# A change to a kernel

A Trainium2 kernel in raw Bass. Each change is traced through the code before it is run; then its result is given, and at the end why.

## The inputs

From the reference program:

~~~python
kernel_name = 'mk_gnn_preln_d1_gnn_r8_7c8c53'
_drawn_inputs = setup_inputs
def setup_inputs(seed: int=0):
    np.random.seed(seed)
    _w = jnp.asarray
    def _rec_inputs():
        import jax
        import jax.numpy as jnp
        _gk = jax.random.key(seed)
        x = -0.0005121 + 1.001 * jax.random.normal(jax.random.fold_in(_gk, 1), (6250, 64), jnp.float32)
        src = jax.random.randint(jax.random.fold_in(_gk, 2), (200000,), 0, 6250, jnp.int32)
        dst = jnp.minimum((6250 * jax.random.uniform(jax.random.fold_in(_gk, 3), (200000,)) ** 2.0).astype(jnp.int32), 49999)
        _o = jnp.argsort(dst, stable=True)
        src = src[_o]
        dst = dst[_o]
        edge_attr_64 = 0.000189758 + 1.00013 * jax.random.normal(jax.random.fold_in(_gk, 12), (200000, 64), jnp.float32)
        return (x, src, dst, edge_attr_64)
    x, src, dst, edge_attr_64 = _rec_inputs()
    def _L0_gnn_setup():
        import jax, jax.numpy as jnp
        import numpy as np
        N_NODES = 6250
        N_EDGES = 100000
        D_NODE = 64
        HID = 64
        N_TGT = 64
        def _init_linear(key, fan_in, fan_out):
            kw, kb = jax.random.split(key)
            bound = 1.0 / np.sqrt(fan_in)
            W = jax.random.uniform(kw, (fan_in, fan_out), minval=-bound, maxval=bound, dtype=jnp.float32)
            b = jax.random.uniform(kb, (fan_out,), minval=-bound, maxval=bound, dtype=jnp.float32)
            return (W, b)
        key = jax.random.key(seed)
        ks = jax.random.split(key, 8)
        x = jax.random.normal(ks[0], (N_NODES, D_NODE), dtype=jnp.float32)
        edge_index = jax.random.randint(ks[1], (2, N_EDGES), 0, N_NODES, dtype=jnp.int64)
        edge_attr = jax.random.normal(ks[2], (N_EDGES, HID), dtype=jnp.float32)
        u = jax.random.normal(ks[3], (1, 16), dtype=jnp.float32)
        batch = jnp.zeros((N_NODES,), dtype=jnp.int64)
        W1a, b1a = _init_linear(ks[4], D_NODE + HID, HID)
        W1b, b1b = _init_linear(ks[5], HID, HID)
        W2a, b2a = _init_linear(ks[6], D_NODE + HID, HID)
        W2b, b2b = _init_linear(ks[7], HID, N_TGT)
        return {'x': x, 'edge_index': edge_index, 'edge_attr': edge_attr, 'u': u, 'batch': batch, 'W1a': W1a, 'b1a': b1a, 'W1b': W1b, 'b1b': b1b, 'W2a': W2a, 'b2a': b2a, 'W2b': W2b, 'b2b': b2b}
    _L0_gnn_all = _L0_gnn_setup()
    _L0_gnn_in = {k: v for k, v in _L0_gnn_all.items() if k in ('u', 'W1a', 'b1a', 'W1b', 'b1b', 'W2a', 'b2a', 'W2b', 'b2b')}
    del _L0_gnn_all
    return {'x': x, 'src': src, 'dst': dst, 'edge_attr_64': edge_attr_64, 'L0_gnn_u': _L0_gnn_in['u'], 'L0_gnn_W1a': _L0_gnn_in['W1a'], 'L0_gnn_b1a': _L0_gnn_in['b1a'], 'L0_gnn_W1b': _L0_gnn_in['W1b'], 'L0_gnn_b1b': _L0_gnn_in['b1b'], 'L0_gnn_W2a': _L0_gnn_in['W2a'], 'L0_gnn_b2a': _L0_gnn_in['b2a'], 'L0_gnn_W2b': _L0_gnn_in['W2b'], 'L0_gnn_b2b': _L0_gnn_in['b2b']}
def setup_inputs(seed=0):
    import zlib
    import numpy as np
    out = dict(_drawn_inputs(seed))
    spreads = {}
    factors = {'edge_attr_64': 8.0,
     'L0_gnn_W1a': 6.748,
     'L0_gnn_b1a': 8.0,
     'L0_gnn_W1b': 2.915,
     'L0_gnn_b1b': 5.064,
     'L0_gnn_b2a': 5.473}
    for name, (base, spread) in spreads.items():
        noise = np.random.default_rng([zlib.crc32(name.encode()), seed]).standard_normal(out[name].shape)
        drawn = base * np.exp(spread * noise) if base else spread * noise
        out[name] = jnp.asarray(drawn.astype(out[name].dtype))
    for name, factor in factors.items():
        out[name] = (out[name] * factor).astype(out[name].dtype)
    return out
~~~

## The kernel

This version passes the check below. Parts that the changes do not touch are left out, as marked.

~~~python
import concourse.bass as bass
from concourse import mybir
from contextlib import ExitStack
N_NODES, D, N_EDGES = 6250, 64, 200000
# ... lines 5 to 18 stand in the diff
NODES = NT * P
# ... lines 20 to 43 stand in the diff
        def pb(name, shape, dt=f32):
            return ctx.enter_context(nc.psum_tensor(name, shape, dt))
        def sem(name):
            return ctx.enter_context(nc.semaphore(name))
        p_table = nc.dram_tensor("p_table", [NODES, D], f32).ap()
        digits = nc.dram_tensor("digits", [4, EDGES], bf16).ap()
        bases = nc.dram_tensor("bases", [1, ALL], i32).ap()
        sums = [nc.dram_tensor(f"sums{k}", [NODES, W], f32).ap() for k in range(TABLES)]
        ident = sb("ident", [P, P])
        upto = sb("upto", [P, P])
        spread = sb("spread", [4, 2, P], bf16)
        wts = sb("wts", [P, WCOLS])
# ... lines 56 to 61 stand in the diff
        xc = sb("xc", [P, NT, D])
        stat = sb("stat", [P, 3, NT])
# ... lines 64 to 93 stand in the diff
        gidx = sb("gidx", [P, RING, TPG], i32)
        grow = sb("grow", [P, RING, TPG, D])
# ... lines 96 to 98 left out
        sidx = sb("sidx", [P, RING, TPG], i32)
        rr = sb("rr", [P, 2, TPG, W])
        vv = sb("vv", [P, RING, TPG, W])
        srcs_ps = [pb(f"srcs_ps{b}", [P, 512]) for b in range(2)]
        dsts_ps = [pb(f"dsts_ps{b}", [P, 512]) for b in range(2)]
        z_ps = [pb(f"z_ps{b}", [P, 512]) for b in range(2)]
        c_ps = [pb(f"c_ps{b}", [P, 512]) for b in range(2)]
        (x_in, w_in, src_in, dst_in, rows_in0, rows_in1, digits_out, bases_out, base_in, base_row_in, ptab_out,
# ... lines 107 to 117 stand in the diff
            sem(n) for n in ("h_ready", "ht_raw", "ht_ready", "ht_kept", "p_raw", "p_ready"))
        et_in, wp_in, dig_in, gathered = ([sem(f"{n}{s}") for s in range(RING)] for n in ("et_in", "wp_in", "dig_in", "gathered"))
        scattered = [sem(f"scattered{k}") for k in range(TABLES)]
        ids_ready, onehot_ready, same_ready, z_ready, zsum_ready, gidx_ready, relu_ready, comb_ready, rows_ready, groups_ended, rank_ready = (
            sem(n) for n in ("ids_ready", "onehot_ready", "same_ready", "z_ready", "zsum_ready", "gidx_ready", "relu_ready",
# ... lines 123 to 159 stand in the diff
                    for s in range(RING):
                        g = i * RING + s
                        sp.wait_ge(z_ready, done(g + 1))
                        load(s, g + RING)
                        sp.dma_start(et[0:D, s, :], e_t[:, bass.ds((g + RING) * GE, GE)]).then_inc(et_in[s], 16)
# ... lines 165 to 180 stand in the diff
                nc.gpsimd.memset(upto[:], 1.0).then_inc(consts_ready, 1)
                nc.gpsimd.iota(trash_i[:], pattern=[[0, 1]], base=TRASH, channel_multiplier=1).then_inc(consts_ready, 1)
                nc.gpsimd.iota(wlane_i[:], pattern=[[0, 1]], base=1 - D, channel_multiplier=1).then_inc(consts_ready, 1)
                nc.gpsimd.memset(spread[:], 0.0).then_inc(consts_ready, 1)
                pool.wait_ge(consts_ready, 5)
                nc.gpsimd.affine_select(out=ident[:], in_=ident[:], compare_op=ALU.not_equal, fill=1.0, base=0,
# ... lines 187 to 207 stand in the diff
                            out=grow[:, slot, k, :], out_offset=None, in_=p_table[:, :],
                            in_offset=bass.IndirectOffsetOnAxis(ap=gidx[:, slot, k:k + 1], axis=0),
# ... lines 210 to 220 stand in the diff
                            out_offset=bass.IndirectOffsetOnAxis(ap=sidx[:, slot, k:k + 1], axis=0),
# ... lines 222 to 296 stand in the diff
                    main(z_ready)
                with act.Else():
                    main(zsum_ready)
                def mlp(b, m):
                    act.wait_ge(at_raw, done(m + 1))
                    act.wait_ge(hid_raw, done(m - 1))
                    nc.scalar.activation(at_st[:, b, :], srcs_ps[b][0:W, :], ACT.Copy).then_inc(at_ready, 1)
                    act.wait_ge(hid_raw, done(m + 1))
                    act.wait_ge(res_raw, done(m - 1))
                    nc.scalar.activation(hid_st[0:D, b, :], z_ps[b][0:D, :], ACT.Relu).then_inc(hid_ready, 1)
                turns_of_two(act, mlp)
            @block.vector
            def _(dve):
                steps = [0]
                def step(ins):
# ... lines 312 to 324 stand in the diff
                mean = stat[:, 0, :].rearrange("p (t a) -> p t a", a=1).to_broadcast([P, NT, D])
                step(nc.vector.tensor_tensor(xc[:], xs[:], mean, ALU.subtract))
                step(nc.vector.tensor_tensor(sq, xc[:], xc[:], ALU.mult))
                nc.vector.tensor_reduce(stat[:, 1, :], sq, AX.X, ALU.add).then_inc(var_ready, 1)
                dve.wait_ge(std_ready, 1)
                step(nc.vector.reciprocal(stat[:, 0, :], stat[:, 2, :]))
                def norm(b, m):
# ... lines 332 to 363 stand in the diff
                step(nc.vector.tensor_scalar(basew[:], basew[:], 1.0, None, ALU.subtract))
                def compare(slot, g):
                    b = slot % 2
                    dve.wait_ge(ids_ready, done(g + 1))
                    dve.wait_ge(z_ready, done(g - RING + 1))
                    nc.vector.tensor_scalar(et[D:P, slot, :], dsts_ps[b][D:P, :], basew[D:P, bass.ds(g, 1)], None,
                                            ALU.is_equal).then_inc(onehot_ready, 1)
                    dve.wait_ge(comb_ready, done(g - 1))
                    for k in range(TPG):
                        ins = nc.vector.scalar_tensor_tensor(
# ... lines 374 to 376 left out
                    ins.then_inc(rank_ready, 1)
                    dve.wait_ge(rank_ready, (g * 2 + 1) + START)
                    nc.vector.scalar_tensor_tensor(out=pick[:, b, :], in0=rank[:, b, :], scalar=1.0,
                                                   in1=src_t[:, bass.ds(g * TPG, TPG)], op0=ALU.is_equal,
                                                   op1=ALU.mult).then_inc(rank_ready, 1)
                    dve.wait_ge(rank_ready, (g * 2 + 2) + START)
                    dve.wait_ge(groups_ended, done(g - RING + 1))
                    nc.vector.tensor_scalar(sidx[:, slot, :], pick[:, b, :], trash[:, 0:1], None, ALU.add).then_inc(same_ready, 1)
                def add(slot, turn, g):
                    b = slot % 2
# ... lines 387 to 417 stand in the diff
                    nc.vector.tensor_tensor(a_st[:, b, :, :], total[:, bass.ds(m * TPG, TPG), :], rcount, ALU.mult).then_inc(a_ready, 1)
                def result(b, m):
                    dve.wait_ge(res_raw, done(m + 1))
# ... lines 421 to 448 stand in the diff
                    t.then_inc(ht_raw, 1)
                def p_rows(b, m):
                    pe.wait_ge(ht_ready, done(m + 1))
                    pe.wait_ge(p_ready, done(m - 1))
                    for k in range(TPG):
# ... lines 454 to 472 stand in the diff
                def ids(slot, turn, g):
                    b = slot % 2
                    pe.wait_ge(dig_in[slot], (turn + 1) * 16)
                    pe.wait_ge(same_ready, done(g - 1))
                    nc.tensor.matmul(dsts_ps[b][:], spread[:, 1, :], dig[:, slot, :], start=True, stop=True)
                    nc.tensor.matmul(srcs_ps[b][:], spread[:, 0, :], dig[:, slot, :], start=True, stop=True).then_inc(ids_ready, 1)
                def z(slot, turn, g):
                    b = slot % 2
                    pe.wait_ge(et_in[slot], (turn + 1) * 16)
                    pe.wait_ge(wp_in[slot], (turn + 1) * 16)
                    pe.wait_ge(relu_ready, done(g - 1))
                    pe.wait_ge(onehot_ready, done(g + 1))
                    for k in range(TPG):
                        t = nc.tensor.matmul(z_ps[b][:, k * D:(k + 1) * D], et[:, slot, k * P:(k + 1) * P], wp[:, slot, :],
                                             start=True, stop=True)
                    t.then_inc(z_ready, 1)
                def combine(slot, g):
                    b = slot % 2
                    pe.wait_ge(same_ready, done(g + 1))
                    pe.wait_ge(relu_ready, done(g + 1))
                    pe.wait_ge(rows_ready, done(g - 1))
                    for k in range(TPG):
                        t = nc.tensor.matmul(c_ps[b][:, k * W:(k + 1) * W], same[:, b, k, :], rr[:, b, k, :],
                                             start=True, stop=True)
# ... lines 497 to 512 stand in the diff
                    pe.sem_inc(pe_past, 1)
                    for k in range(TPG):
                        t = nc.tensor.transpose(srcs_ps[b][0:W, k * P:(k + 1) * P], a_st[:, b, k, :], ident[:])
                    t.then_inc(at_raw, 1)
                def mlp(b, m):
                    pe.wait_ge(at_ready, done(m + 1))
                    pe.wait_ge(hid_ready, done(m - 1))
                    nc.tensor.matmul(z_ps[b][0:D, :], wts[0:W, C_W2A_TOP:C_W2A_TOP + D], ht[:, bass.ds(m * GE, GE)],
                                     start=True, stop=False)
                    nc.tensor.matmul(z_ps[b][0:D, :], wc[:], at_st[:, b, :], start=False, stop=True).then_inc(hid_raw, 1)
                    pe.wait_ge(hid_ready, done(m + 1))
                    pe.wait_ge(res_ready, done(m - 1))
                    for k in range(TPG):
# ... lines 526 to 532 stand in the diff
    import concourse.bacc as bacc
    from concourse.bass_utils import run_bass_kernel_spmd
    more = EDGES - N_EDGES
    e_t = np.pad(np.asarray(edge_attr_64), ((0, more), (0, 0))).T
    src_p = np.pad(np.asarray(src), (0, more), constant_values=PAD_NODE)
# ... lines 538 to 550 stand in the diff
    nc = bacc.Bacc("TRN2", target_bir_lowering=False, num_devices=1)
    args = [nc.dram_tensor(n, a.shape, mybir.dt.from_np(a.dtype), kind="ExternalInput").ap() for n, a in arrays.items()]
# ... lines 553 to 556 left out
~~~

## The check

Each version is built for the chip and then run in the instruction-level simulator with its race detector on. The run must end, and the outputs must be finite and agree with the reference within bounds. A version can fail by a data race, a semaphore race, a deadlock, NaN or inf, wrong values, a read of memory that it has not written, or a refusal by the build. The simulator fills memory that was never written with NaN and refuses most reads of bytes that still belong to an earlier tile. The race detector takes semaphore waits and drains, with what follows from them, as order. Queue order serves between TensorE's matmuls and transposes, except in the row-tile case below; on another engine it does not order a compute instruction's write after an earlier compute instruction's read, whatever the distance. It also counts as data races, when nothing orders them, two engines on one PSUM bank and 32-partition quadrant, reads included; two matmuls from different row tiles of one tiling mode into one bank and quadrant; and two Pool instructions in which different Q7 cores both read or both write the same 16 partitions, the cores being counted from each operand's start partition. A wait on an engine's compute instruction covers its earlier compute instructions. Most reads of SBUF or PSUM bytes last written under another tensor's name are refused, padding included.

## Change 1, to the kernel above

~~~diff
--- before.py
+++ after.py
@@ -5,14 +5,15 @@
 P = 128
 TPG = 4
 GE = P * TPG
-RING = 4
-TURNS = -(-N_EDGES // (GE * RING))
-GROUPS = TURNS * RING
-EXTRA = 8
-ALL = GROUPS + EXTRA
+RING = 6
+GROUPS = -(-N_EDGES // GE)
+TURNS = GROUPS // RING
+LEFT = GROUPS % RING
+ROWG = 4
+ROWP = -(-(GROUPS + RING) // ROWG)
+ALL = ROWP * ROWG
 EDGES = ALL * GE
 COLS = EDGES // P
-ROWP = ALL // RING
 NT = -(-N_NODES // P)
 NT += -NT % TPG
 NTURNS = NT // TPG
@@ -20,24 +21,25 @@
 W = D + 1
 PAD_NODE = N_NODES
 TRASH = N_NODES + 1
-REUSE = 1
-TABLES = TPG * REUSE
+TABLES = 6
+LAG = -(-TABLES // TPG)
 WIN = P - D
 START = RING + 1
 EPS = 1e-5
 C_W1A_TOP = 0
 C_W1A_BOT = C_W1A_TOP + D
-C_W1B_T = C_W1A_BOT + RING * D
+C_W1B_T = C_W1A_BOT + D
 C_W2A_TOP = C_W1B_T + W
 C_W2A_BOT = C_W2A_TOP + D
 C_W2B = C_W2A_BOT + D
 WCOLS = C_W2B + D
+CHUNKS = [(0, 1)] + [(m, m + 4) for m in range(1, NTURNS, 4)]
 def done(n):
     return n + START
 def gnn_kernel(nc, x, e_t, src_col, dst_col, src_row, dst_row, weights, out):
     f32, i32, bf16 = mybir.dt.float32, mybir.dt.int32, mybir.dt.bfloat16
     ALU, ACT, AX = mybir.AluOpType, mybir.ActivationFunctionType, mybir.AxisListType
-    assert TRASH + P <= NODES
+    assert TRASH + P <= NODES and RING * TPG % TABLES == 0 and RING % 2 == 0 and NTURNS % 4 == 1
     with ExitStack() as ctx:
         def sb(name, shape, dt=f32):
             return ctx.enter_context(nc.sbuf_tensor(name, shape, dt))
@@ -56,6 +58,7 @@
         wc = sb("wc", [W, D])
         trash_i = sb("trash_i", [P, 1], i32)
         trash = sb("trash", [P, 1])
+        untrash = sb("untrash", [P, 1])
         epsb = sb("epsb", [P, 1])
         ones = sb("ones", [ROWP, P])
         xs = sb("xs", [P, NT, D])
@@ -64,30 +67,27 @@
         h_st = sb("h_st", [P, 2, TPG, D])
         ht_st = sb("ht_st", [W, 2, GE])
         ht = sb("ht", [W, NODES])
-        tab = [sb(f"tab{k}", [P, NT * W]) for k in range(4)]
+        tab = [sb(f"tab{k}", [P, NT * W]) for k in range(TABLES)]
         a_st = sb("a_st", [P, 2, TPG, W])
         at_st = sb("at_st", [W, 2, GE])
-        hid_st = sb("hid_st", [W, 2, GE])
-        sq = tab[1][:, 0:NT * D].rearrange("p (t d) -> p t d", d=D)
+        hid_st = ht_st
+        sq = tab[5][:, 0:NT * D].rearrange("p (t d) -> p t d", d=D)
         srcf = sb("srcf", [P, COLS])
         src_t = sb("src_t", [P, COLS])
-        dsti = sb("dsti", [P, COLS], i32)
+        dsti = tab[5][:, 0:COLS].bitcast(i32)
         basew = sb("basew", [P, ALL])
         base_i = sb("base_i", [P, ALL], i32)
         wlane_i = sb("wlane_i", [P, 1], i32)
         wlane = sb("wlane", [P, 1])
-        glow = sb("glow", [ROWP, 2, RING])
-        glow_i = sb("glow_i", [ROWP, RING], i32)
-        wide = sb("wide", [ROWP, RING])
+        glow = sb("glow", [ROWP, 2, ROWG])
+        glow_i = sb("glow_i", [ROWP, ROWG], i32)
+        wide = sb("wide", [ROWP, ROWG])
         wides = sb("wides", [ROWP, 1])
         fits = sb("fits", [P, 1])
         fits_i = sb("fits_i", [P, 1], i32)
         ids_i = src_t[:].bitcast(i32)
-        row_i = [sb(f"row_i{r}", [ROWP, RING * GE], i32) for r in range(2)]
-        dig_i = tab[3][0:ROWP, 0:RING * GE].bitcast(i32)
-        dig_j = tab[2][0:ROWP, 0:RING * GE].bitcast(i32)
-        dig_b = sb("dig_b", [ROWP, 4, RING * GE], bf16)
-        dstf = tab[1][0:ROWP, 0:RING * GE]
+        row_i = [tab[1 + r][0:ROWP, 0:ROWG * GE].bitcast(i32) for r in range(2)]
+        row_d = [tab[3 + r][0:ROWP, 0:ROWG * GE].bitcast(bf16).rearrange("p (d c) -> p d c", d=2) for r in range(2)]
         et = sb("et", [P, RING, GE])
         wp = sb("wp", [P, RING, D])
         dig = sb("dig", [4, RING, GE], bf16)
@@ -107,11 +107,13 @@
          res_out) = (
             sem(n) for n in ("x_in", "w_in", "src_in", "dst_in", "rows_in0", "rows_in1", "digits_out", "bases_out",
                              "base_in", "base_row_in", "ptab_out", "res_out"))
-        sums_in = [sem(f"sums_in{k}") for k in range(TABLES)]
+        sums_in = [sem(f"sums_in{c}") for c in range(len(CHUNKS))]
         rows_in = [rows_in0, rows_in1]
-        zeros_ready, consts_ready, ones_ready, digits_ready, bases_ready, wides_ready, fits_raw, flag_ready, wc_raw, wc_ready = (
-            sem(n) for n in ("zeros_ready", "consts_ready", "ones_ready", "digits_ready", "bases_ready", "wides_ready",
+        hi_ready, lo_ready = ([sem(f"{n}{r}") for r in range(2)] for n in ("hi_ready", "lo_ready"))
+        zeros_ready, consts_ready, ones_ready, src_ready, bases_ready, wides_ready, fits_raw, flag_ready, wc_raw, wc_ready = (
+            sem(n) for n in ("zeros_ready", "consts_ready", "ones_ready", "src_ready", "bases_ready", "wides_ready",
                              "fits_raw", "flag_ready", "wc_raw", "wc_ready"))
+        pool_sum, ht_ones = sem("pool_sum"), sem("ht_ones")
         dve_step, var_ready, std_ready, pool_past, pe_past = (
             sem(n) for n in ("dve_step", "var_ready", "std_ready", "pool_past", "pe_past"))
         h_ready, ht_raw, ht_ready, ht_kept, p_raw, p_ready = (
@@ -123,37 +125,55 @@
                              "comb_ready", "rows_ready", "groups_ended", "rank_ready"))
         total_ready, a_ready, at_raw, at_ready, hid_raw, hid_ready, res_raw, res_ready = (
             sem(n) for n in ("total_ready", "a_ready", "at_raw", "at_ready", "hid_raw", "hid_ready", "res_raw", "res_ready"))
+        def ended(t):
+            return 16 * (1 + len(range(t, GROUPS * TPG, TABLES)))
+        def main_loop(eng, step):
+            with eng.Fori(0, TURNS) as i:
+                for s in range(RING):
+                    step(s, i, i * RING + s)
+            for s in range(LEFT):
+                step(s, TURNS, TURNS * RING + s)
         def turns_of_two(eng, turn):
             with eng.Fori(0, NTURNS // 2) as i:
                 for b in range(2):
                     turn(b, i * 2 + b)
             if NTURNS % 2:
                 turn(0, NTURNS - 1)
+        def one_ahead(eng, first, second):
+            first(0, 0)
+            with eng.Fori(0, NTURNS // 2) as i:
+                for b in range(2):
+                    first(1 - b, i * 2 + b + 1)
+                    second(b, i * 2 + b)
+            second(0, NTURNS - 1)
         with nc.Block() as block:
             @block.sync
             def _(sp):
+                sp.dma_start(row_i[0], dst_row).then_inc(rows_in[0], 16)
                 sp.dma_start(xs[:], x.rearrange("(p t) d -> p t d", t=NT)).then_inc(x_in, 16)
-                for r, row in enumerate((dst_row, src_row)):
-                    sp.dma_start(row_i[r][:], row).then_inc(rows_in[r], 16)
+                sp.dma_start(row_i[1], src_row).then_inc(rows_in[1], 16)
                 sp.dma_start(wts[:], weights).then_inc(w_in, 16)
-                sp.dma_start(dsti[:], dst_col).then_inc(dst_in, 16)
                 for s in range(RING):
                     sp.dma_start(et[0:D, s, :], e_t[:, s * GE:(s + 1) * GE]).then_inc(et_in[s], 16)
                 sp.wait_ge(bases_ready, 1)
-                sp.dma_start(bases.rearrange("a (p r) -> (a p) r", r=RING), glow_i[:]).then_inc(bases_out, 16)
-                sp.wait_ge(digits_ready, 2)
-                sp.dma_start(digits[2:4].rearrange("r (p c) -> p r c", p=ROWP), dig_b[:, 2:4, :]).then_inc(digits_out, 16)
-                sp.wait_ge(digits_ready, 4)
-                sp.dma_start(digits[0:2].rearrange("r (p c) -> p r c", p=ROWP), dig_b[:, 0:2, :]).then_inc(digits_out, 16)
+                sp.dma_start(bases.rearrange("a (p r) -> (a p) r", r=ROWG), glow_i[:]).then_inc(bases_out, 16)
                 sp.wait_ge(bases_out, 16)
                 sp.dma_start(base_i[:], bases.to_broadcast([P, ALL])).then_inc(base_in, 16)
+                table, half = p_table.rearrange("(p t) d -> p t d", t=NT), NTURNS // 2
+                for m, n in ((0, half), (half, NTURNS)):
+                    sp.wait_ge(p_ready, done(n))
+                    sp.dma_start(table[:, m * TPG:n * TPG, :], xc[:, m * TPG:n * TPG, :]).then_inc(ptab_out, 16)
+                for r, at in enumerate((2, 0)):
+                    sp.wait_ge(hi_ready[r], 1)
+                    sp.wait_ge(lo_ready[r], 1)
+                    sp.dma_start(digits[at:at + 2].rearrange("d (p c) -> p d c", p=ROWP), row_d[r]).then_inc(digits_out, 16)
                 sp.wait_ge(base_in, 16)
                 sp.wait_ge(digits_out, 32)
+                sp.wait_ge(ptab_out, 32)
                 def load(slot, g):
                     base = sp.value_load(base_i[0:1, bass.ds(g, 1)], min_val=0, max_val=N_NODES - 1)
                     sp.dma_start(dig[:, slot, :], digits[:, bass.ds(g * GE, GE)]).then_inc(dig_in[slot], 16)
                     sp.dma_start(wp[D:P, slot, :], p_table[bass.ds(base, WIN), :]).then_inc(wp_in[slot], 16)
-                sp.wait_ge(ptab_out, 16)
                 for s in range(RING):
                     load(s, s)
                 with sp.Fori(0, TURNS) as i:
@@ -165,16 +185,23 @@
                 for s in range(RING):
                     for ring in (et_in, wp_in, dig_in):
                         sp.wait_ge(ring[s], 16 * (TURNS + 1))
-                for k in range(TABLES):
-                    sp.wait_ge(scattered[k], 16 * (GROUPS // REUSE + 1))
-                    sp.dma_start(tab[k][:], sums[k].rearrange("(p t) w -> p (t w)", t=NT)).then_inc(sums_in[k], 16)
-                sp.wait_ge(res_ready, done(NTURNS))
+                sp.wait_ge(relu_ready, done(GROUPS + 1))
+                for t in range(TABLES):
+                    sp.wait_ge(scattered[t], ended(t))
+                for c, (m, n) in enumerate(CHUNKS):
+                    for t in range(TABLES):
+                        sp.dma_start(tab[t][:, m * TPG * W:n * TPG * W],
+                                     sums[t].rearrange("(p t) w -> p (t w)", t=NT)[:, m * TPG * W:n * TPG * W]
+                                     ).then_inc(sums_in[c], 16)
                 full = N_NODES // NT
                 rest = N_NODES - full * NT
-                sp.dma_start(out[0:full * NT, :].rearrange("(p t) d -> p t d", t=NT), xc[0:full, :, :]).then_inc(res_out, 16)
+                rows = out[0:full * NT, :].rearrange("(p t) d -> p t d", t=NT)
+                for m, n in ((0, CHUNKS[-1][0]), CHUNKS[-1]):
+                    sp.wait_ge(res_ready, done(n))
+                    sp.dma_start(rows[:, m * TPG:n * TPG, :], xc[0:full, m * TPG:n * TPG, :]).then_inc(res_out, 16)
                 sp.dma_start(out[full * NT:, :].rearrange("(p t) d -> p t d", t=rest),
                              xc[full:full + 1, 0:rest, :]).then_inc(res_out, 16)
-                sp.wait_ge(res_out, 32)
+                sp.wait_ge(res_out, 48)
             @block.gpsimd
             def _(pool):
                 nc.gpsimd.memset(ident[:], 0.0).then_inc(consts_ready, 1)
@@ -187,21 +214,22 @@
                                         pattern=[[-1, P]], channel_multiplier=1).then_inc(consts_ready, 1)
                 nc.gpsimd.affine_select(out=upto[:], in_=upto[:], compare_op=ALU.is_ge, fill=0.0, base=0,
                                         pattern=[[-1, P]], channel_multiplier=1).then_inc(consts_ready, 1)
-                nc.gpsimd.affine_select(out=spread[:], in_=spread[:], compare_op=ALU.not_equal, fill=float(P), base=0,
+                nc.gpsimd.affine_select(out=spread[:], in_=spread[:], compare_op=ALU.not_equal, fill=1.0, base=0,
                                         pattern=[[-2, 2], [0, P]], channel_multiplier=1).then_inc(consts_ready, 1)
                 pool.wait_ge(consts_ready, 8)
                 nc.gpsimd.affine_select(out=spread[:], in_=spread[:], compare_op=ALU.not_equal, fill=1.0, base=-1,
                                         pattern=[[-2, 2], [0, P]], channel_multiplier=1).then_inc(consts_ready, 1)
+                nc.gpsimd.tensor_copy(trash[:], trash_i[:]).then_inc(consts_ready, 1)
+                nc.gpsimd.tensor_copy(wlane[:], wlane_i[:]).then_inc(consts_ready, 1)
+                pool.wait_ge(consts_ready, 11)
+                nc.gpsimd.tensor_scalar(untrash[:], trash[:], -1.0, None, ALU.mult).then_inc(consts_ready, 1)
                 nc.gpsimd.memset(tab[0][:], 0.0).then_inc(zeros_ready, 1)
                 pool.wait_ge(zeros_ready, 1)
+                pool.wait_ge(x_in, 16)
                 for k in range(TABLES):
                     pool.dma_start(sums[k].rearrange("(p t) w -> p (t w)", t=NT), tab[0][:]).then_inc(scattered[k], 16)
-                pool.sem_inc(ht_kept, START)
-                def keep(b, m):
-                    pool.wait_ge(ht_ready, done(m + 1))
-                    nc.gpsimd.tensor_copy(ht[:, bass.ds(m * GE, GE)], ht_st[:, b, :]).then_inc(ht_kept, 1)
-                pool.wait_ge(ones_ready, 5)
-                turns_of_two(pool, keep)
+                pool.wait_ge(consts_ready, 12)
+                nc.gpsimd.memset(ht[D:W, :], 1.0).then_inc(ht_ones, 1)
                 def gather(slot):
                     for k in range(TPG):
                         nc.gpsimd.indirect_dma_start(
@@ -210,11 +238,11 @@
                         ).then_inc(gathered[slot], 16)
                 def scatter(slot, turn, g):
                     for k in range(TPG):
-                        t = (slot % REUSE) * TPG + k
+                        before, t = divmod(slot * TPG + k, TABLES)
                         if k == 0:
                             pool.wait_ge(same_ready, done(g + 1))
                             pool.wait_ge(rows_ready, done(g + 1))
-                        pool.wait_ge(scattered[t], (turn * (RING // REUSE) + slot // REUSE + 1) * 16)
+                        pool.wait_ge(scattered[t], (turn * (RING * TPG // TABLES) + before + 1) * 16)
                         pool.sem_inc(pool_past, 1)
                         nc.gpsimd.indirect_dma_start(
                             out=sums[t][:, :],
@@ -222,75 +250,76 @@
                             in_=vv[:, slot, k, :], in_offset=None, compute_op=ALU.add,
                         ).then_inc(scattered[t], 16)
                     pool.sem_inc(groups_ended, 1)
-                pool.sem_inc(groups_ended, START - REUSE)
+                pool.sem_inc(groups_ended, START - LAG)
                 pool.wait_ge(flag_ready, 1)
                 fit = pool.value_load(fits_i[0:1, 0:1], min_val=0, max_val=1)
                 with pool.If(fit == 1):
-                    with pool.Fori(0, TURNS) as i:
-                        for s in range(RING):
-                            scatter(s, i, i * RING + s)
+                    main_loop(pool, scatter)
                 with pool.Else():
-                    pool.wait_ge(ptab_out, 16)
-                    pool.wait_ge(gidx_ready, done(0))
+                    pool.dma_start(dsti, dst_col).then_inc(dst_in, 16)
+                    pool.wait_ge(ptab_out, 32)
+                    pool.wait_ge(gidx_ready, done(1))
                     for s in range(RING - 1):
                         gather(s)
-                    with pool.Fori(0, TURNS) as i:
-                        for s in range(RING):
-                            g = i * RING + s
-                            pool.wait_ge(gidx_ready, done(g))
-                            pool.wait_ge(zsum_ready, done(g))
-                            pool.sem_inc(pool_past, 1)
-                            gather((s + RING - 1) % RING)
-                            scatter(s, i, g)
-                    for s in range(RING - 1):
-                        pool.wait_ge(gathered[s], 16 * TPG * (TURNS + 1))
-                    pool.wait_ge(gathered[RING - 1], 16 * TPG * TURNS)
+                    def both(slot, turn, g):
+                        pool.wait_ge(gidx_ready, done(g + 1))
+                        pool.wait_ge(zsum_ready, done(g))
+                        pool.sem_inc(pool_past, 1)
+                        gather((slot + RING - 1) % RING)
+                        scatter(slot, turn, g)
+                    main_loop(pool, both)
+                    for s in range(RING):
+                        pool.wait_ge(gathered[s], 16 * TPG * len(range(s, GROUPS + RING - 1, RING)))
+                for c, (m, n) in enumerate(CHUNKS):
+                    part = slice(m * TPG * W, n * TPG * W)
+                    pool.wait_ge(sums_in[c], 16 * TABLES)
+                    for t in (4, 5):
+                        nc.gpsimd.tensor_tensor(tab[3][:, part], tab[3][:, part], tab[t][:, part], ALU.add).then_inc(pool_sum, 1)
+                        pool.wait_ge(pool_sum, 2 * c + t - 3)
             @block.scalar
             def _(act):
                 act.dma_start(ids_i, src_col).then_inc(src_in, 16)
                 act.sem_inc(ht_ready, START)
-                act.sem_inc(p_ready, START)
+                act.sem_inc(ht_kept, START)
                 act.sem_inc(relu_ready, START)
                 act.sem_inc(rows_ready, START)
                 act.sem_inc(at_ready, START)
                 act.sem_inc(hid_ready, START)
+                for r in range(2):
+                    act.wait_ge(rows_in[r], 16)
+                    nc.scalar.activation(row_d[r][:, 0, :], row_i[r], ACT.Copy).then_inc(hi_ready[r], 1)
+                act.wait_ge(src_in, 16)
+                nc.scalar.activation(srcf[:], ids_i, ACT.Copy).then_inc(src_ready, 1)
+                act.wait_ge(src_ready, 1)
+                act.wait_ge(consts_ready, 12)
+                nc.scalar.activation(src_t[:], srcf[:], ACT.Identity, bias=untrash[:]).then_inc(src_ready, 1)
                 act.wait_ge(w_in, 16)
-                act.wait_ge(ones_ready, 1)
+                bottom = wts[0:D, C_W1A_BOT:C_W1A_BOT + D].rearrange("p (r d) -> p r d", r=1).to_broadcast([D, RING, D])
+                nc.scalar.activation(wp[0:D, :, :], bottom, ACT.Copy).then_inc(wc_ready, 1)
+                act.wait_ge(wc_raw, 1)
+                nc.scalar.activation(wc[:], c_ps[0][0:W, 0:D], ACT.Copy).then_inc(wc_ready, 1)
+                act.wait_ge(ones_ready, 4)
                 act.wait_ge(var_ready, 1)
                 nc.scalar.activation(stat[:, 2, :], stat[:, 1, :], ACT.Sqrt, bias=epsb[:], scale=1.0 / D).then_inc(std_ready, 1)
-                def p_rows(b, m):
+                def h_keep(b, m):
                     act.wait_ge(ht_raw, done(m + 1))
-                    act.wait_ge(ht_kept, done(m - 1))
                     act.wait_ge(p_raw, done(m - 1))
                     nc.scalar.activation(ht_st[0:D, b, :], srcs_ps[b][0:D, :], ACT.Relu).then_inc(ht_ready, 1)
-                def p_keep(b, m):
-                    act.wait_ge(p_raw, done(m + 1))
-                    nc.scalar.activation(xc[:, bass.ds(m * TPG, TPG), :],
-                                         z_ps[b][:, 0:TPG * D].rearrange("p (t d) -> p t d", d=D), ACT.Copy).then_inc(p_ready, 1)
-                def p_turn(b, m):
-                    p_rows(b, m)
-                    p_keep(b, m)
-                turns_of_two(act, p_turn)
-                act.wait_ge(p_ready, done(NTURNS))
-                act.dma_start(p_table.rearrange("(p t) d -> p t d", t=NT), xc[:]).then_inc(ptab_out, 16)
-                nc.scalar.activation(wp[0:D, :, :], wts[0:D, C_W1A_BOT:C_W1A_BOT + RING * D].rearrange("p (r d) -> p r d", d=D),
-                                     ACT.Copy).then_inc(wc_ready, 1)
-                act.wait_ge(wc_raw, 1)
-                nc.scalar.activation(wc[:], c_ps[0][0:W, 0:D], ACT.Copy).then_inc(wc_ready, 1)
+                    nc.scalar.activation(ht[0:D, bass.ds(m * GE, GE)], srcs_ps[b][0:D, :], ACT.Relu).then_inc(ht_kept, 1)
+                turns_of_two(act, h_keep)
                 def main(summed):
                     def relu(b, g):
                         act.wait_ge(summed, done(g + 1))
                         nc.scalar.activation(rr[:, b, :, 0:D], z_ps[b][:, 0:TPG * D].rearrange("p (t d) -> p t d", d=D),
                                              ACT.Relu).then_inc(relu_ready, 1)
+                    def step(slot, turn, g):
+                        act.wait_ge(comb_ready, done(g + 1))
+                        act.wait_ge(groups_ended, done(g - RING + 1))
+                        nc.scalar.activation(vv[:, slot, :, :], c_ps[slot % 2][:, 0:TPG * W].rearrange("p (t w) -> p t w", w=W),
+                                             ACT.Copy).then_inc(rows_ready, 1)
+                        relu((slot + 1) % 2, g + 1)
                     relu(0, 0)
-                    with act.Fori(0, TURNS) as i:
-                        for s in range(RING):
-                            g = i * RING + s
-                            act.wait_ge(comb_ready, done(g + 1))
-                            act.wait_ge(groups_ended, done(g - RING + 1))
-                            nc.scalar.activation(vv[:, s, :, :], c_ps[s % 2][:, 0:TPG * W].rearrange("p (t w) -> p t w", w=W),
-                                                 ACT.Copy).then_inc(rows_ready, 1)
-                            relu((s + 1) % 2, g + 1)
+                    main_loop(act, step)
                 act.wait_ge(flag_ready, 1)
                 fit = act.value_load(fits_i[0:1, 0:1], min_val=0, max_val=1)
                 with act.If(fit == 1):
@@ -312,13 +341,20 @@
                     steps[0] += 1
                     ins.then_inc(dve_step, 1)
                     dve.wait_ge(dve_step, steps[0])
-                for s in (h_ready, onehot_ready, same_ready, zsum_ready, gidx_ready, rank_ready, a_ready, res_ready):
+                for s in (h_ready, p_ready, onehot_ready, same_ready, zsum_ready, gidx_ready, rank_ready, a_ready, res_ready):
                     dve.sem_inc(s, START)
                 nc.vector.memset(epsb[:], EPS).then_inc(ones_ready, 1)
                 nc.vector.memset(ones[:], 1.0).then_inc(ones_ready, 1)
-                for st in (ht_st, hid_st):
-                    nc.vector.memset(st[D:W, :, :], 1.0).then_inc(ones_ready, 1)
+                nc.vector.memset(ht_st[D:W, :, :], 1.0).then_inc(ones_ready, 1)
                 nc.vector.memset(rr[:, :, :, D:W], 1.0).then_inc(ones_ready, 1)
+                dve.wait_ge(rows_in[0], 16)
+                by_group = row_i[0].rearrange("p (r c) -> p r c", r=ROWG)
+                step(nc.vector.tensor_reduce(glow[:, 0, :], by_group, AX.X, ALU.min))
+                nc.vector.tensor_copy(glow_i[:], glow[:, 0, :]).then_inc(bases_ready, 1)
+                step(nc.vector.tensor_reduce(glow[:, 1, :], by_group, AX.X, ALU.max))
+                step(nc.vector.tensor_tensor(wide[:], glow[:, 1, :], glow[:, 0, :], ALU.subtract))
+                step(nc.vector.tensor_scalar(wide[:], wide[:], float(WIN - 1), None, ALU.is_gt))
+                nc.vector.tensor_reduce(wides[:], wide[:], AX.X, ALU.add).then_inc(wides_ready, 1)
                 dve.wait_ge(x_in, 16)
                 step(nc.vector.tensor_reduce(stat[:, 0, :], xs[:], AX.X, ALU.add))
                 step(nc.vector.tensor_scalar(stat[:, 0, :], stat[:, 0, :], 1.0 / D, None, ALU.mult))
@@ -332,32 +368,20 @@
                     dve.wait_ge(ht_raw, done(m - 1))
                     rstd = stat[:, 0, bass.ds(m * TPG, TPG)].rearrange("p (t a) -> p t a", a=1).to_broadcast([P, TPG, D])
                     nc.vector.tensor_tensor(h_st[:, b, :, :], xc[:, bass.ds(m * TPG, TPG), :], rstd, ALU.mult).then_inc(h_ready, 1)
-                turns_of_two(dve, norm)
-                dve.wait_ge(rows_in[0], 16)
-                step(nc.vector.tensor_copy(dstf, row_i[0][:]))
-                by_group = dstf.rearrange("p (r c) -> p r c", r=RING)
-                step(nc.vector.tensor_reduce(glow[:, 0, :], by_group, AX.X, ALU.min))
-                nc.vector.tensor_copy(glow_i[:], glow[:, 0, :]).then_inc(bases_ready, 1)
-                step(nc.vector.tensor_reduce(glow[:, 1, :], by_group, AX.X, ALU.max))
-                for r, at in enumerate((2, 0)):
-                    dve.wait_ge(rows_in[r], 16)
-                    nc.vector.tensor_scalar(dig_i, row_i[r][:], 7, None, ALU.arith_shift_right)
-                    step(nc.vector.tensor_scalar(dig_j, row_i[r][:], P - 1, None, ALU.bitwise_and))
-                    nc.vector.tensor_copy(dig_b[:, at, :], dig_i).then_inc(digits_ready, 1)
-                    nc.vector.tensor_copy(dig_b[:, at + 1, :], dig_j).then_inc(digits_ready, 1)
-                    dve.wait_ge(digits_ready, 2 * r + 2)
-                step(nc.vector.tensor_tensor(wide[:], glow[:, 1, :], glow[:, 0, :], ALU.subtract))
-                step(nc.vector.tensor_scalar(wide[:], wide[:], float(WIN - 1), None, ALU.is_gt))
-                nc.vector.tensor_reduce(wides[:], wide[:], AX.X, ALU.add).then_inc(wides_ready, 1)
+                def p_keep(b, m):
+                    dve.wait_ge(p_raw, done(m + 1))
+                    nc.vector.tensor_scalar(xc[:, bass.ds(m * TPG, TPG), :],
+                                            z_ps[b][:, 0:TPG * D].rearrange("p (t d) -> p t d", d=D), 1.0, None,
+                                            ALU.mult).then_inc(p_ready, 1)
+                one_ahead(dve, norm, p_keep)
+                for r in range(2):
+                    dve.wait_ge(hi_ready[r], 1)
+                    nc.vector.tensor_tensor(row_d[r][:, 1, :], row_i[r], row_d[r][:, 0, :], ALU.subtract).then_inc(lo_ready[r], 1)
                 dve.wait_ge(fits_raw, 1)
                 step(nc.vector.tensor_scalar(fits[:], c_ps[1][:, 0:1], 0.0, None, ALU.is_equal))
                 nc.vector.tensor_copy(fits_i[:], fits[:]).then_inc(flag_ready, 1)
-                dve.wait_ge(consts_ready, 9)
-                dve.wait_ge(src_in, 16)
-                nc.vector.tensor_copy(wlane[:], wlane_i[:])
-                nc.vector.tensor_copy(trash[:], trash_i[:])
-                step(nc.vector.tensor_copy(srcf[:], ids_i))
-                step(nc.vector.tensor_scalar(src_t[:], srcf[:], trash[:, 0:1], None, ALU.subtract))
+                dve.wait_ge(consts_ready, 12)
+                dve.wait_ge(src_ready, 2)
                 dve.wait_ge(base_in, 16)
                 step(nc.vector.tensor_copy(basew[:], base_i[:]))
                 step(nc.vector.tensor_scalar(basew[:], basew[:], wlane[:, 0:1], fits[:, 0:1], ALU.add, ALU.mult))
@@ -387,31 +411,34 @@
                     dve.wait_ge(z_ready, done(g + 1))
                     dve.wait_ge(gathered[slot], (turn + 1) * (16 * TPG))
                     z = z_ps[b][:, 0:TPG * D].rearrange("p (t d) -> p t d", d=D)
+                    nc.vector.tensor_scalar(gidx[:, slot, :], dsti[:, bass.ds((g + RING) * TPG, TPG)], 1.0, None,
+                                            ALU.mult).then_inc(gidx_ready, 1)
                     nc.vector.tensor_tensor(z, z, grow[:, slot, :, :], ALU.add).then_inc(zsum_ready, 1)
-                    nc.vector.tensor_copy(gidx[:, slot, :], dsti[:, bass.ds((g + RING) * TPG, TPG)]).then_inc(gidx_ready, 1)
                 fit = dve.value_load(fits_i[0:1, 0:1], min_val=0, max_val=1)
                 with dve.If(fit == 1):
                     compare(0, 0)
-                    with dve.Fori(0, TURNS) as i:
-                        for s in range(RING):
-                            compare((s + 1) % RING, i * RING + s + 1)
+                    main_loop(dve, lambda slot, turn, g: compare((slot + 1) % RING, g + 1))
                 with dve.Else():
                     dve.wait_ge(dst_in, 16)
                     nc.vector.tensor_copy(gidx[:].rearrange("p r t -> p (r t)"), dsti[:, 0:RING * TPG]).then_inc(gidx_ready, 1)
                     compare(0, 0)
                     add(0, 0, 0)
-                    with dve.Fori(0, TURNS) as i:
-                        for s in range(RING):
-                            g = i * RING + s
-                            compare((s + 1) % RING, g + 1)
-                            add((s + 1) % RING, i + (s + 1) // RING, g + 1)
-                dve.wait_ge(sums_in[0], 16)
-                for k in range(1, TABLES):
-                    dve.wait_ge(sums_in[k], 16)
-                    step(nc.vector.tensor_tensor(tab[0][:], tab[0][:], tab[k][:], ALU.add))
+                    def compare_add(slot, turn, g):
+                        compare((slot + 1) % RING, g + 1)
+                        add((slot + 1) % RING, turn + (slot + 1) // RING, g + 1)
+                    main_loop(dve, compare_add)
                 total = tab[0][:].rearrange("p (t w) -> p t w", w=W)
-                step(nc.vector.tensor_scalar(stat[:, 1, :], total[:, :, D], 1.0, None, ALU.max))
-                step(nc.vector.reciprocal(stat[:, 2, :], stat[:, 1, :]))
+                def sum_tables(c):
+                    m, n = CHUNKS[c]
+                    part = slice(m * TPG * W, n * TPG * W)
+                    tiles = slice(m * TPG, n * TPG)
+                    dve.wait_ge(sums_in[c], 16 * TABLES)
+                    for t in (1, 2):
+                        step(nc.vector.tensor_tensor(tab[0][:, part], tab[0][:, part], tab[t][:, part], ALU.add))
+                    dve.wait_ge(pool_sum, 2 * (c + 1))
+                    step(nc.vector.tensor_tensor(tab[0][:, part], tab[0][:, part], tab[3][:, part], ALU.add))
+                    step(nc.vector.tensor_scalar(stat[:, 1, tiles], total[:, tiles, D], 1.0, None, ALU.max))
+                    step(nc.vector.reciprocal(stat[:, 2, tiles], stat[:, 1, tiles]))
                 def mean_of(b, m):
                     dve.wait_ge(at_raw, done(m - 1))
                     rcount = stat[:, 2, bass.ds(m * TPG, TPG)].rearrange("p (t a) -> p t a", a=1).to_broadcast([P, TPG, W])
@@ -421,28 +448,28 @@
                     nc.vector.tensor_tensor(xc[:, bass.ds(m * TPG, TPG), :],
                                             c_ps[b][:, 0:TPG * D].rearrange("p (t d) -> p t d", d=D),
                                             xs[:, bass.ds(m * TPG, TPG), :], ALU.add).then_inc(res_ready, 1)
+                sum_tables(0)
                 mean_of(0, 0)
-                def res_turn(b, m):
-                    mean_of(1 - b, m + 1)
-                    result(b, m)
-                with dve.Fori(0, (NTURNS - 1) // 2) as i:
-                    for b in range(2):
-                        res_turn(b, i * 2 + b)
-                if NTURNS % 2 == 0:
-                    res_turn(0, NTURNS - 2)
+                for c in range(1, len(CHUNKS)):
+                    sum_tables(c)
+                    with dve.Fori(0, 2) as i:
+                        for b in range(2):
+                            m = CHUNKS[c][0] + i * 2 + b
+                            mean_of(1 - b, m)
+                            result(b, m - 1)
                 result((NTURNS - 1) % 2, NTURNS - 1)
             @block.tensor
             def _(pe):
                 for s in (ht_raw, p_raw, ids_ready, z_ready, comb_ready, at_raw, hid_raw, res_raw):
                     pe.sem_inc(s, START)
-                pe.wait_ge(consts_ready, 9)
-                pe.wait_ge(ones_ready, 5)
+                pe.wait_ge(consts_ready, 12)
+                pe.wait_ge(ones_ready, 4)
                 pe.wait_ge(w_in, 16)
                 nc.tensor.matmul(c_ps[0][0:W, 0:D], wts[0:D, C_W1B_T:C_W1B_T + W], wts[0:D, C_W2A_BOT:C_W2A_BOT + D],
                                  start=True, stop=True).then_inc(wc_raw, 1)
                 def transposes(b, m):
                     pe.wait_ge(h_ready, done(m + 1))
-                    pe.wait_ge(ht_ready, done(m - 1))
+                    pe.wait_ge(ht_kept, done(m - 1))
                     pe.sem_inc(pe_past, 1)
                     for k in range(TPG):
                         t = nc.tensor.transpose(srcs_ps[b][0:D, k * P:(k + 1) * P], h_st[:, b, k, :], ident[:])
@@ -454,19 +481,9 @@
                         t = nc.tensor.matmul(z_ps[b][:, k * D:(k + 1) * D], ht_st[:, b, k * P:(k + 1) * P],
                                              wts[0:W, C_W1A_TOP:C_W1A_TOP + D], start=True, stop=True)
                     t.then_inc(p_raw, 1)
-                def one_ahead(first, second):
-                    first(0, 0)
-                    with pe.Fori(0, (NTURNS - 1) // 2) as i:
-                        for b in range(2):
-                            first(1 - b, i * 2 + b + 1)
-                            second(b, i * 2 + b)
-                    if NTURNS % 2 == 0:
-                        first(1, NTURNS - 1)
-                        second(0, NTURNS - 2)
-                    second((NTURNS - 1) % 2, NTURNS - 1)
-                one_ahead(transposes, p_rows)
                 pe.wait_ge(wides_ready, 1)
                 nc.tensor.matmul(c_ps[1][:, 0:1], ones[:], wides[:], start=True, stop=True).then_inc(fits_raw, 1)
+                one_ahead(pe, transposes, p_rows)
                 pe.wait_ge(wc_ready, 2)
                 pe.wait_ge(flag_ready, 1)
                 pe.wait_ge(p_ready, done(NTURNS))
@@ -497,16 +514,16 @@
                     t.then_inc(comb_ready, 1)
                 ids(0, 0, 0)
                 z(0, 0, 0)
-                with pe.Fori(0, TURNS) as i:
-                    for s in range(RING):
-                        g = i * RING + s
-                        nxt, turn = (s + 1) % RING, i + (s + 1) // RING
-                        ids(nxt, turn, g + 1)
-                        combine(s, g)
-                        z(nxt, turn, g + 1)
+                def group(slot, turn, g):
+                    nxt, its_turn = (slot + 1) % RING, turn + (slot + 1) // RING
+                    ids(nxt, its_turn, g + 1)
+                    combine(slot, g)
+                    z(nxt, its_turn, g + 1)
+                main_loop(pe, group)
                 pe.wait_ge(relu_ready, done(GROUPS + 1))
                 pe.wait_ge(same_ready, done(GROUPS + 1))
                 pe.wait_ge(ht_kept, done(NTURNS))
+                pe.wait_ge(ht_ones, 1)
                 def mean_t(b, m):
                     pe.wait_ge(a_ready, done(m + 1))
                     pe.wait_ge(at_ready, done(m - 1))
@@ -526,7 +543,7 @@
                         t = nc.tensor.matmul(c_ps[b][:, k * D:(k + 1) * D], hid_st[:, b, k * P:(k + 1) * P],
                                              wts[0:W, C_W2B:C_W2B + D], start=True, stop=True)
                     t.then_inc(res_raw, 1)
-                one_ahead(mean_t, mlp)
+                one_ahead(pe, mean_t, mlp)
 def kernel(x, src, dst, edge_attr_64, L0_gnn_u, L0_gnn_W1a, L0_gnn_b1a, L0_gnn_W1b, L0_gnn_b1b, L0_gnn_W2a, L0_gnn_b2a,
            L0_gnn_W2b, L0_gnn_b2b):
     import numpy as np
@@ -538,13 +555,13 @@
     dst_p = np.pad(np.asarray(dst), (0, more), mode="edge")
     w1a, w1b, w2a, w2b = (np.asarray(w) for w in (L0_gnn_W1a, L0_gnn_W1b, L0_gnn_W2a, L0_gnn_W2b))
     b1a, b1b, b2a, b2b = (np.asarray(b)[None] for b in (L0_gnn_b1a, L0_gnn_b1b, L0_gnn_b2a, L0_gnn_b2b))
-    parts = [np.concatenate([w1a[:D], b1a])] + [w1a[D:]] * RING + [np.concatenate([w1b, b1b]).T, np.concatenate([w2a[:D], b2a]), w2a[D:],
+    parts = [np.concatenate([w1a[:D], b1a])] + [w1a[D:]] + [np.concatenate([w1b, b1b]).T, np.concatenate([w2a[:D], b2a]), w2a[D:],
                                                                   np.concatenate([w2b, b2b])]
     arrays = {
         "x": np.pad(np.asarray(x), ((0, NODES - N_NODES), (0, 0))),
         "e_t": e_t,
         "src_col": src_p.reshape(COLS, P).T, "dst_col": dst_p.reshape(COLS, P).T,
-        "src_row": src_p.reshape(ROWP, RING * GE), "dst_row": dst_p.reshape(ROWP, RING * GE),
+        "src_row": src_p.reshape(ROWP, ROWG * GE), "dst_row": dst_p.reshape(ROWP, ROWG * GE),
         "weights": np.concatenate([np.pad(p, ((0, P - len(p)), (0, 0))) for p in parts], axis=1),
     }
     arrays = {"in_" + n: np.ascontiguousarray(a) for n, a in arrays.items()}
~~~

### Trace

1. The hunks, in order.
- Constants: RING 6, GROUPS = ceil(200000/512) = 391, TURNS 65, LEFT 1, ROWG 4, ROWP 100, ALL 400, COLS 1600, NT 52, NTURNS 13, TABLES 6, LAG 2, START 7, CHUNKS (0,1),(1,5),(5,9),(9,13).
- Buffers: six `tab`; `row_i` in tab[1], tab[2]; `row_d` in tab[3], tab[4]; `sq` and `dsti` in tab[5]; `hid_st = ht_st`; new `untrash`.
- Semaphores: `sums_in` per chunk, `hi_ready`, `lo_ready`, `src_ready`, `pool_sum`, `ht_ones`.
- Helpers: `ended`, `main_loop`, `one_ahead`.
- SP: new load order, p_table store in halves, chunked table loads and stores.
- Pool: constants, a ones row in `ht`, six-table scatter, part of the table sum.
- ACT: digit and source casts, `h_keep` with two reads of `srcs_ps`.
- DVE: `p_keep`, low digits, chunked sums.
- PE: waits on `ht_kept`, `fits` matmul moved ahead, shared `one_ahead`.
- Host: packing follows ROWG.

2. Digits. Ids stay below 8192, where bf16 steps by 32 at most. The high part is the rounded id and the low part at most 31 in size, exact in bf16. `spread` gets 1.0 at partition 2r, then at 2r+1, so the matmul adds high and low exactly. Destination digits go to rows 2:4 and source digits to 0:2, matching `spread[:, 1, :]` and `spread[:, 0, :]`. Values are right.

3. Does the six-table scatter count correctly? Entry e = 24·turn + 4·slot + k uses table e % 6, and 24 is a multiple of 6. The wait is `(turn * 4 + before + 1) * 16`, the zero fill plus e // 6 earlier scatters. First trip: slot 0, k 0 waits 16. Slot 1, k 2 is e = 6, table 0, and waits 32. Last group: turn 65, slot 0, e = 1560..1563, waiting (260 + 1)·16; `ended` counts 1564 entries. After group g is issued, entries through 4g−3 have finished, so groups through g−2 have. `groups_ended` starts at 5, and after group g it is done(g−1), which says exactly that. The reuse waits `done(g - RING + 1)` need groups through g−6, signalled after group g−4, so there is no cycle.

4. Ring loads. Slot 0 receives groups 0, 6, …, 390 and slot 1 receives 1, …, 391: 66 each. The tail calls `ids(1, 65, 391)` and waits 66·16, which is loaded. The largest loaded group is 395, below ALL. Parity of g and slot agree because RING is even. This holds.

5. Aliased tables. SP loads tab[1..4] after `lo_ready` and `digits_out`, so the reads of `row_i` and `row_d` are finished. tab[0] feeds the zero stores, which the `scattered` waits cover. tab[5] as `sq` is last read before DVE's later signals. `dsti` is used only in the Else branch, and `relu_ready` there follows `zsum_ready`, which is placed after the index copy. Views share the tensor's name. Space: two more tables add 27040 bytes and the ring about 10.8 KB; removing `row_i`, `dig_b`, `dsti` and `hid_st` takes away 43264, so the total shrinks.

6. Constants. Five, then three, then three increments, and `untrash` makes 12. ACT waits 12 before reading the bias and DVE waits 12 before `wlane` and `trash`. `ids_i` is read into `srcf`, `src_ready` 1 is awaited, then `src_t` is overwritten. `ones_ready` now counts four. These close.

7. First pipeline, `xc`. `norm(m)` reads xc block m and `p_keep(m)` overwrites it. Between them stand `h_ready`, the transposes, `ht_ready`, the matmul and `p_raw` awaited by DVE, so the overwrite is ordered. SP stores blocks after `p_ready` done(6) and done(13).

8. First pipeline, `srcs_ps`. ACT now reads the bank twice per m: Relu into `ht_st` (`ht_ready`), then Relu into `ht` (`ht_kept`). `transposes` waits `ht_kept, done(m - 1)`, which covers the read of m−2 before bank b is rewritten; m = 12 waits for m = 10. Inside the loop that is right. The question is who protects the last reads, m = 11 in bank 1 and m = 12 in bank 0.

9. m = 11: `p_rows(12)` waits `ht_ready, done(13)`, the first activation of m = 12. A wait on an engine's compute instruction covers its earlier compute instructions, so `ht_kept` of m = 11 is included. Bank 1 is safe.

10. m = 12: its second activation comes after the instruction that gives `ht_ready` done(13). On PE the next writer of `srcs_ps[0]` is `ids(0, 0, 0)`: `matmul(srcs_ps[b][:], spread[:, 0, :], ...)`, over all 128 partitions. Its waits after the pipeline are `wc_ready` 2, `flag_ready` 1, `p_ready` done(13), `dig_in[0]` 16 and `same_ready` done(−1) = 6, already met by START.

11. Does any of these follow from the last `ht_kept`? `wc_ready` is now incremented by ACT before `h_keep` starts; before the change it came after the pipeline. `p_ready` is now DVE's, from `p_raw`, which depends on `ht_ready` and not on the last `ht_kept`. `flag_ready` comes from DVE after `lo_ready`, which used `hi_ready`, an early ACT signal. `dig_in[0]` comes from SP after `base_in`, `digits_out` and `ptab_out`, all from DVE or the early ACT casts. ACT's next increment after `h_keep` is `relu_ready`, which needs `z_ready` and hence comes after `ids(0)`. The only wait on `ht_kept` done(13) is `pe.wait_ge(ht_kept, done(NTURNS))`, after the whole main loop. The printed spans join without a gap from the `p_ready` wait to `def ids`, so no hidden line intervenes.

12. The ScalarE read of `srcs_ps[0][0:D]` and the TensorE write of the same bank and quadrants 0 and 1 are therefore unordered. The Trainium skill's PSUM page says that TensorE and ScalarE on one bank and quadrant must be kept apart with semaphores, and that the hardware does not arbitrate. In time the digit loads make ACT finish long before, but elapsed time is not an order for the detector.

13. Remaining places. `sums_in[c]` waits 96, which needs all six loads. `pool_sum` runs 1, 2, then 3, 4, and DVE waits 2(c+1). Chunk columns are disjoint. m runs 1..12 in `mean_of`, results 0..11, then 12 last. The output has three stores, 48. `ht_ones` is awaited by PE before `mlp`. `hid_st` keeps the ones row of `ht_st`. The new bf16 `bitcast` of a table slice and the integer-input reduce depend on builder behaviour not shown; nothing printed forbids them.

14. Weighing: values, counts and space close. The one fault is the last `ht_kept` read of `srcs_ps[0]` against the first `ids` matmul, missing an order on every schedule. The forecast is a data race on that PSUM bank.

Verdict before the run: it fails with a data race (chance of passing: 8 in 100).

### Result

The version failed with a data race.

~~~text
PsumBankConflict: PSUM bank conflict (core 0): PE WRITE(srcs_ps0) and the earlier Activation READ(srcs_ps0) both use PSUM bank 0, partitions 0-31, and nothing orders them: the earlier instruction is Activation instruction #34 and engine PE is only synchronized with Activation instructions through #33.
Prior Instruction I-1123 : ACT Activation out=[dt.float32@ht_set+6144:[[6656, 64], [1, 512]]] in=[dt.float32@srcs_ps0_set:[[512, 64], [1, 512]], 0, 1, 0] func=ActivationFunctionType.Relu  update:S[ht_kept]++1
Current Instruction I-2620 :  PE Matmult out=[dt.float32@srcs_ps0_set:[[512, 128], [1, 512]]] in=[dt.bfloat16@dig_set:[[3072, 4], [1, 512]], dt.bfloat16@spread_set:[[256, 4], [1, 128]]] start_tensor_calc=True stop_tensor_calc=True tile_size=(32, 128) tile_position=(0, 0)  update:S[ids_ready]++1
~~~

## Trying a fix

Steps 10 to 12 found this fault: Activation #34, I-1123, is the last `ht_kept` Relu reading `srcs_ps0`; I-2620 is `ids(0, 0, 0)` writing it, with PE synchronized only through #33. PE must wait for `ht_kept` at `done(NTURNS)` before `ids`, not only before `mean_t`.

~~~diff
--- before.py
+++ after.py
@@ -488,4 +488,5 @@
                 pe.wait_ge(flag_ready, 1)
                 pe.wait_ge(p_ready, done(NTURNS))
+                pe.wait_ge(ht_kept, done(NTURNS))
                 def ids(slot, turn, g):
                     b = slot % 2
~~~

ACT adds START and then 13 to `ht_kept`, so `done(13)`, 20, arrives with the last Relu and precedes both `ids` matmuls. ACT needs only the transposes and `p_rows`, already issued, so no cycle forms and no space is used. `z_ps` and `c_ps` are guarded by `p_ready`, `wc_ready` and `flag_ready`. The remaining risk is a fault later in the main loop or the table sums that this stop hid. Chance of passing: 80 in 100.

The patched version failed with a data race.

~~~text
RaceCondition: Serialization hazard (Pool instruction with Q7 core 0 writing SBUF partitions 64-79 then Pool instruction with Q7 core 4 writing SBUF partitions 64-79): the earlier instruction is Pool instruction #25 and engine Pool is only synchronized with Pool instructions through #18 when the current instruction issues; two Q7 cores both reading, or both writing, the same 16 SBUF partitions at the same time can corrupt data and hang the Pool engine (seen on trn2 hardware). Make the Pool engine wait for the earlier instruction's completion before it issues the current one.
Earlier instruction:
I-444 :  PL Memset wait:S[consts_ready]>=12 out=[dt.float32@ht_set+425984:[[6656, 1], [1, 6656]]] mode=Const constant=1065353216  update:S[ht_ones]++1
Current instruction:
[cut]
~~~

### A second try, on top of the first

The conflict on `srcs_ps0` is gone; this message shows another fault that it hid. I-444, Pool #25, is `nc.gpsimd.memset(ht[D:W, :], 1.0)`, which the change added on Pool. Its operand starts at partition 64, so Q7 core 0 serves that row, while in an operand starting at partition 0 core 4 serves partitions 64-79. Pool is synchronized only through #18: the six zero-fill DMAs make #18 the `tab[0]` memset, awaited by `zeros_ready`. Only PE awaits `ht_ones`. The current instruction is cut; likely it is the first `tensor_tensor` into `tab[3]`, the next printed Pool compute instruction. A repair must make Pool wait for `ht_ones`; directly behind the memset, that covers every later Pool instruction in both branches.

~~~diff
--- before.py
+++ after.py
@@ -231,4 +231,5 @@
                 pool.wait_ge(consts_ready, 12)
                 nc.gpsimd.memset(ht[D:W, :], 1.0).then_inc(ht_ones, 1)
+                pool.wait_ge(ht_ones, 1)
                 def gather(slot):
                     for k in range(TPG):
~~~

The memset raises `ht_ones` to 1 by itself, after `consts_ready` 12, so Pool's wait always ends and orders core 0's write before any later Pool instruction. PE's own wait for 1 is unaffected. Each later `tensor_tensor` starts at partition 0 and is followed by a `pool_sum` wait, so the same slip does not recur there. What remains is a fault in the table sums or the second pipeline that this stop hid. Chance of passing: 85 in 100.

The patched version passed the check.

The pass confirms that both waits close the reported races; the version was not run on a chip. It cures both and gives up PE's overlap with the last `ht` copy and Pool's with its memset. The old `ht_kept` wait is now redundant. That "#18 the `tab[0]` memset" is a guess: twelve printed compute instructions precede it, and how waits are numbered is not shown. The second try's "must" is too strict: with the ones row written by another engine, no such pair of Pool instructions would be left. The second message's current instruction is guessed too, as "likely".

## Why change 1 failed

Steps 10 to 12 and the tries have the causes. The first rule is in the Trainium skill's PSUM page: two engines on one bank and quadrant need a semaphore between them. Before the change ACT read `srcs_ps` once per `m` in the first pipeline, and its own later `p_ready` increments, awaited by PE at `done(NTURNS)`, covered that read. The change moved `p_ready` to DVE.

The second rule is in the Trainium skill's GPSIMD page: consecutive Pool instructions are no barrier between Q7 cores. Since the cores are counted from an operand's start partition, Pool needs a wait or an explicit drain between an instruction that writes from partition 64 and a later one that writes over all partitions. Before the change, Pool copied all rows of `ht_st` into `ht` from partition 0, and the table sums ran on DVE.

On a chip the page says an overlap raises `PSUM_COLLISION` and spoils the read; nothing in the code excludes it. That it would overlap in time is not run: several DMAs stand between, so a chip would likely escape in most runs, but the hazard is real.

The trace in hindsight. Steps 8 to 12 decided the first failure: two reads per `m`, the last unprotected, and the search through each wait ahead of `ids`. Step 12's "ACT finish long before" was not measured. Step 5's "tab[5] as `sq` is last read before DVE's later signals" names no closing wait, and its space total is a partial sum. Step 13 left the `bitcast` and the integer reduce open; the patched version keeps both, so the result settles them for this check. Steps 2 to 4 recount correctly: 1564 entries, 66 groups in each of slots 0 and 1, and the parity of `g` and slot.

Step 14's "The one fault" is false, as the first try showed. Step 13 names only PE's wait on `ht_ones`, and the trace does not ask what orders Pool's memset of `ht[D:W, :]` before later Pool instructions whose cores are counted from another start partition. The first run stopped at the PSUM conflict and hid that pair.

To carry over. When a change adds a second read of a PSUM bank with its own semaphore, check that the next phase's first write to that bank is ordered after the last read, by a wait on that read's semaphore or on a signal that follows from it; a wait on the first read does not cover the second. When it adds a Pool instruction that starts at another partition, check that a wait, direct or through another engine, or an explicit drain orders it before each later Pool compute instruction in which a different core reads the same 16 partitions that it reads, or writes the same 16 partitions that it writes.
